# A change to a kernel

A Trainium2 kernel in raw Bass for eight cores. Each change is traced through the code before it is run; then its result is given, and at the end why.

## The inputs

From the reference program:

~~~python
kernel_name = 'mk_seq_preln_d1_jaxref_1024_8fc87c'
def setup_inputs(seed: int = 0):
    np.random.seed(seed)
    _w = jnp.asarray
    def _L0_attn_setup():
        import jax, jax.numpy as jnp
        import numpy as np
        import math
        N_HEADS, D_HEAD, D_MODEL = (16, 64, 1024)
        B, S = (4, 2048)
        NEG_MASK = -100000.0
        key = jax.random.key(seed)
        ks = jax.random.split(key, 9)
        bound = math.sqrt(6.0 / (D_MODEL + D_HEAD))
        def w(k):
            return jax.random.uniform(k, (N_HEADS, D_MODEL, D_HEAD), jnp.float32, -bound, bound)
        return {'x': jax.random.normal(ks[0], (B, S, D_MODEL), jnp.float32), 'Q_w': w(ks[1]), 'Q_b': jnp.zeros((N_HEADS, D_HEAD), jnp.float32), 'K_w': w(ks[2]), 'K_b': jnp.zeros((N_HEADS, D_HEAD), jnp.float32), 'V_w': w(ks[3]), 'V_b': jnp.zeros((N_HEADS, D_HEAD), jnp.float32), 'O_w': jax.random.uniform(ks[4], (N_HEADS, D_HEAD, D_MODEL), jnp.float32, -bound, bound), 'O_b': jnp.zeros((D_MODEL,), jnp.float32)}
    _L0_attn_in = _L0_attn_setup()
    def _L0_ffn_setup():
        import jax, jax.numpy as jnp
        import numpy as np
        B, S, D_MODEL, D_HIDDEN = (4, 2048, 1024, 4096)
        def act_quant(x):
            scale = 127.0 / jnp.clip(jnp.max(jnp.abs(x), axis=-1, keepdims=True), 1e-05)
            return jnp.clip(jnp.round(x * scale), -128, 127) / scale
        def weight_quant(w):
            scale = 1.0 / jnp.clip(jnp.mean(jnp.abs(w)), 1e-05)
            return jnp.clip(jnp.round(w * scale), -1, 1) / scale
        def bit_linear(x, w):
            xq = x + jax.lax.stop_gradient(act_quant(x) - x)
            wq = w + jax.lax.stop_gradient(weight_quant(w) - w)
            return jnp.einsum('bsd,hd->bsh', xq, wq)
        def depthwise_conv1d(x_bcl, w, b):
            y = jax.lax.conv_general_dilated(x_bcl, w, window_strides=(1,), padding=[(1, 1)], dimension_numbers=('NCH', 'OIH', 'NCH'), feature_group_count=x_bcl.shape[1])
            return y + b[None, :, None]
        key = jax.random.key(seed)
        ks = jax.random.split(key, 5)
        lim1 = 1.0 / np.sqrt(D_MODEL)
        lim2 = 1.0 / np.sqrt(D_HIDDEN)
        limc = 1.0 / np.sqrt(3.0)
        return {'x': jax.random.normal(ks[0], (B, S, D_MODEL), dtype=jnp.float32), 'w1': jax.random.uniform(ks[1], (D_HIDDEN, D_MODEL), jnp.float32, -lim1, lim1), 'conv_w': jax.random.uniform(ks[2], (D_HIDDEN, 1, 3), jnp.float32, -limc, limc), 'conv_b': jax.random.uniform(ks[3], (D_HIDDEN,), jnp.float32, -limc, limc), 'w2': jax.random.uniform(ks[4], (D_MODEL, D_HIDDEN), jnp.float32, -lim2, lim2)}
    _L0_ffn_in = _L0_ffn_setup()
    _d = {
        "L0_attn_x": _L0_attn_in["x"],
        "L0_attn_Q_w": _L0_attn_in["Q_w"],
        "L0_attn_Q_b": _L0_attn_in["Q_b"],
        "L0_attn_K_w": _L0_attn_in["K_w"],
        "L0_attn_K_b": _L0_attn_in["K_b"],
        "L0_attn_V_w": _L0_attn_in["V_w"],
        "L0_attn_V_b": _L0_attn_in["V_b"],
        "L0_attn_O_w": _L0_attn_in["O_w"],
        "L0_attn_O_b": _L0_attn_in["O_b"],
        "L0_ffn_w1": _L0_ffn_in["w1"],
        "L0_ffn_conv_w": _L0_ffn_in["conv_w"],
        "L0_ffn_conv_b": _L0_ffn_in["conv_b"],
        "L0_ffn_w2": _L0_ffn_in["w2"],
    }
    _x0 = _d["L0_attn_x"]
    _d["L0_attn_x"] = jax.random.normal(jax.random.fold_in(jax.random.key(seed), 1), (16, 2048, 1024), dtype=_x0.dtype)
    del _x0
    return _d
~~~

## The kernel

This version passes the check below. Parts that the changes do not touch are left out, as marked.

~~~python
import contextlib
import numpy as np
import concourse.bass as bass
import concourse.mybir as mybir
from concourse.bass_utils import run_bass_kernel_spmd
F32 = mybir.dt.float32
BF16 = mybir.dt.bfloat16
F16 = mybir.dt.float16
FP8 = mybir.dt.float8e4
AF = mybir.ActivationFunctionType
ALU = mybir.AluOpType
AX = mybir.AxisListType
# ... lines 13 to 25 left out
def plan_front(nseq, NP):
    NTL = nseq * NP
    NU = 4 * NTL
    NEVER = 1e9
    steps = [(t, hp, kc) for t in range(NTL) for hp in range(8) for kc in range(4 * (t % NP + 1))]
# ... lines 31 to 37 left out
    at = {}
# ... lines 39 to 41 left out
    for t in range(NTL):
        for u in range(4):
            if t >= 1:
                xf.append(("R", 4 * (t - 1) + u))
            if 4 * (t + 1) + u + 1 < NU:
                xf.append(("L", 4 * (t + 1) + u + 1))
    xf += [("R", 4 * (NTL - 1) + u) for u in range(4)]
    xf_slot = {what: k for k, what in enumerate(xf)}
    PIECES = dict(xT=1, K=8, Q=8, V=8, N=4, B=1, turn=1, O=9, xqT=1, OB=8, W=1)
    COST = dict(xT=0.6, K=0.225, Q=0.225, V=0.225, N=0.225, B=0.1, turn=0.35, O=0.225, xqT=0.75,
                OB=0.225, W=0.3)
    count = dict.fromkeys(PIECES, 0)
    HOP = 0.2
    def put(eng, item, dur, after=0.0):
        clock[eng] = max(clock[eng], after + HOP) + dur
        order[eng].append(item)
        return clock[eng]
    def when(time, fn):
        later.append((time, len(later) + 1e-3 * len(jobs), fn))
        later.sort(key=lambda e: e[0])
    def known(key, margin=HOP):
        return at.get(key, NEVER) + margin <= clock["pe"]
    def transfer(item, megabytes, after, margin, key=None):
        def start():
            clock["sp"] = max(clock["sp"], clock["pe"]) + 0.35
            clock["dma"] = max(clock["dma"], clock["sp"]) + megabytes / 0.17
            order["sp"].append(item)
            if key is not None:
                at[key] = clock["dma"] + 2.2
        when(after + margin, start)
    def load_rows(k, after):
        if k < len(xf):
            transfer(("xf", k), 0.524, max(after, 53.0) if k > XF_SLOTS else after, 0.8, ("xf", k))
    def rows_free(what, after):
        load_rows(xf_slot[what] + XF_SLOTS, after)
    def idle_piece():
        n = state["xm"]
        if n < NU and known(("rs1", n)) and (n == 0 or known(("xT", n - 1), 0.0)):
            state["xm"] += 1
            at["xm", n] = put("dve", ("xm", n), 0.85)
            rows_free(("L", n), at["xm", n])
            return True
        n = state["stats"]
        if n < min(NU, state["xm"] + 1) and known(("xf", xf_slot["L", n])):
            state["stats"] += 1
            end = put("dve", ("stats", n), 1.75)
            at["rs1", n] = put("pool", ("rs1", n), 1.0, end)
            return True
        n = state["quant"]
        if n < NU and known(("rs2", n)) and (n == 0 or known(("xqT", n - 1), 0.0)):
# ... lines 92 to 98 stand in the diff
            end = put("dve", (kind, i), 1.1 if kind == "min2" and i % 2 else 0.72)
            if kind == "min2" and i % 2:
                at["rs2", i // 2] = put("pool", ("rs2", i // 2), 1.0, end)
            return True
        w = state["ternb"]
        if w < TERN and known(("terna", w)):
            state["ternb"] += 1
            end = put("dve", ("ternb", w), 0.5)
            load_weight(SUMS + w + W_SLOTS, end)
            return True
        w = state["wsum"]
        if w < min(SUMS, state["pace"]) and known(("wl", w)):
            state["wsum"] += 1
            end = put("dve", ("wsum", w), 0.72)
            load_weight(w + W_SLOTS, end)
            return True
        return False
    def load_weight(w, after):
        if w < SUMS + TERN:
            transfer(("wload", w), 0.262, after, 0.8, ("wl", w))
    def idle_pool():
        w = state["terna"]
        if w < min(TERN, state["pace"] - SUMS) and known(("wl", SUMS + w)):
            state["terna"] += 1
            at["terna", w] = put("pool", ("terna", w), 1.55)
            return True
        return False
    def advance():
        while later and later[0][0] <= clock["pe"]:
            later.pop(0)[2]()
        while clock["dve"] <= clock["pe"] and idle_piece():
            pass
        while clock["pool"] <= clock["pe"] and idle_pool():
            pass
    def pe(item, dur, after=0.0):
        clock["pe"] = max(clock["pe"], after) + dur
        order["pe"].append(item)
        advance()
    def squares():
        while True:
            m = state["square"]
            if ("kq", m) not in at or m // 4 > state["ndone"]:
                return
            state["square"] = m + 1
            at["sq", m] = put("pool", ("sq", m), 1.06, at["kq", m])
    def finished(job, kind, n):
        t = clock["pe"]
        if kind == "xT":
            at["xT", n] = t
            at["xh", n] = put("dve", ("xh", n, job), 0.72, t)
        elif kind in "KQ":
            tile, oc = divmod(n, 8)
            eng = "dve" if (tile % NP == 0 and tile > 0) else "act"
            end = put(eng, (kind, n, job), 0.73, t)
            at["kq", 16 * tile + (8 if kind == "Q" else 0) + oc] = end
            when(end, squares)
        elif kind == "V":
            tile = n // 8
            put("act" if tile == 0 or tile % NP == 1 else "dve", ("V", n, job), 0.72, t)
        elif kind == "N":
            end = put("dve", ("N", n, job), 1.4 if n % 4 == 3 else 0.75, t)
            state["ndone"] = n + 1
            squares()
            if n % 4 == 3:
                def root():
                    end = put("pool", ("root", n // 4), 0.65)
                    when(end + HOP, diag)
                def diag():
                    at["dg", n // 4] = put("dve", ("bdiag", n // 4), 0.3)
                when(end + HOP, root)
        elif kind == "B":
            at["cb", n] = put("dve", ("cbias", n, job), 0.2, t)
        elif kind == "turn":
            at["tt", n] = put("dve", ("tt", n, job), 0.45, t)
        elif kind == "O":
            end = put("dve", ("x2", n, job), 0.72, t)
            at["O", n] = t
            halves.extend([("bn2", n), ("max2", n), ("min2", n)])
            if n % 2 == 1:
                rows_free(("R", n // 2), end)
                transfer(("x2", n // 2), 0.262, end, 0.5)
        elif kind == "xqT":
            at["xqT", n] = t
            end = put("dve", ("xqT", n, job), 0.75, t)
            if n % 2 == 1:
                transfer(("xq", n // 2), 0.524, end, 0.3)
        elif kind == "OB":
            at["OB", n] = put("dve", ("OB", n, job), 0.7, t)
# ... lines 187 to 189 left out
        elif kind == "W":
            put("dve", ("wscale", 0, job), 0.5, t)
    def ready(kind, n):
        if kind == "xT":
            return at.get(("xm", n), NEVER)
        if kind in "KQV":
# ... lines 196 to 200 left out
            if kind == "Q" and n >= Q_SLOTS:
                tp, hpp = divmod(n - Q_SLOTS, 8)
                if ("log", step_of[tp, hpp, 4 * (tp % NP) + 3]) not in at:
                    return NEVER
            if t >= NP and t % NP == 0:
# ... lines 206 to 218 left out
        if kind == "O":
            if ("OB", 1) not in at:
                return NEVER
            if n >= 4 and ("xq", n // 2 - 2) not in at:
# ... lines 223 to 225 left out
        if kind == "xqT":
            return at.get(("xq", n), NEVER)
# ... lines 228 to 234 left out
        kind, n = jobs[job]
# ... lines 236 to 242 left out
        for i, (kind, n) in enumerate(pend):
# ... lines 244 to 284 left out
    def attend(st):
# ... lines 286 to 290 left out
        if hp == 4 and kc == 4 * (t % NP):
            flush(lambda k, m: k == "V" and m < 8 * t + 8)
        cols = 8 if kc < 4 * (t % NP) else 8 - 2 * (kc - 4 * (t % NP))
        pe(("attend", st), 0.08 + 0.037 * cols)
        at["att", st] = clock["pe"]
        if kc == 4 * (t % NP) + 3:
            flush(lambda k, m: k == "turn" and m <= n - 2)
            at["av", n] = put("dve", ("norm", n), 1.0, clock["pe"])
            pend.insert(0, ("turn", n))
    def projections(q):
        return ([("N", 4 * q + i) for i in range(2)] + [("K", 8 * q + i) for i in range(8)]
                + [("B", q)] + [("N", 4 * q + i) for i in range(2, 4)]
                + [("Q", 8 * q + i) for i in range(8)] + [("V", 8 * q + i) for i in range(4 if q == NTL - 1 else 8)])
    heavy = [i for i, s in enumerate(steps) if 0 < s[0] < NP]
# ... lines 305 to 307 left out
    for t in range(-1, NTL):
        q = t + 1
        new = [("xT", 4 * q + u) for u in range(4)] if q < NTL and q != 1 else []
# ... lines 311 to 313 left out
        if t == NTL - 1:
            new = [("V", 8 * t + i) for i in range(4, 8)] + new
        if t == NP + 1:
# ... lines 317 to 319 left out
        if q < NTL and q != 1:
# ... lines 321 to 326 left out
        if t == NTL - 1:
            ahead_at = 4 * len(mine) // 8
        for j, st in enumerate(mine):
            hp, kc = steps[st][1:]
            o = max(0, kc - 4 * (t % NP))
            idle(exp_end.get(st - 2, 0.0) + 0.1)
            pe(("logits", st), 0.34 + (0.12 if kc >= 4 * (t % NP) else 0.0) - 0.07 * o)
            at["log", st] = clock["pe"]
            exp_end[st] = put("act", ("exp", st), (1.12, 0.91, 0.69, 0.48)[o],
                              max(clock["pe"], at["cb", t]))
            if t == NTL - 1 and j == ahead_at:
                transfer(("ahead", 0), 1.4, clock["pe"], 2.0)
# ... lines 339 to 343 left out
            if t == NTL - 1:
                state["pace"] = SUMS + TERN * (j + 1) // len(mine)
        if q < NTL:
            flush(lambda k, n: k == "O" or k in "KQ" and n < 8 * q + 8 or k == "N" and n < 4 * q + 4
                  or k == "B" and n <= q or k == "V" and n < 8 * q + (4 if q == NTL - 1 else 8))
    for st in range(len(steps) - LAG, len(steps)):
        attend(st)
    t = NTL - 1
    flush(lambda k, n: True)
    pend += [("xqT", 4 * t + u) for u in range(4)] + [("O", 8 * t + i) for i in range(8)]
    flush(lambda k, n: True)
    while later or halves or state["ternb"] < TERN:
        clock["pe"] += 0.2
        advance()
    return steps, jobs, order, xf, clock
def build_program(nseq, S):
    NP = S // 512
    NT = S // 128
    NCT = S // 512
    SP2 = S + 2
    XQ0 = 32
    nc = bass.Bass("TRN2", target_bir_lowering=False)
    t_x = nc.dram_tensor("x", [nseq, S, D], F32, kind="ExternalInput").ap()
    t_qw = nc.dram_tensor("qw", [128, 8192], F32, kind="ExternalInput").ap()
    t_kw = nc.dram_tensor("kw", [128, 8192], F32, kind="ExternalInput").ap()
    t_vw = nc.dram_tensor("vw", [128, 8192], F32, kind="ExternalInput").ap()
    t_ow = nc.dram_tensor("ow", [128, 8192], F32, kind="ExternalInput").ap()
    t_qb = nc.dram_tensor("qbias", [128, 8], F32, kind="ExternalInput").ap()
    t_kb = nc.dram_tensor("kbias", [128, 8], F32, kind="ExternalInput").ap()
    t_vb = nc.dram_tensor("vbias", [128, 8], F32, kind="ExternalInput").ap()
    t_ob = nc.dram_tensor("obias", [D], F32, kind="ExternalInput").ap()
    t_w1 = nc.dram_tensor("w1", [32, 128, D], F32, kind="ExternalInput").ap()
    t_cw = nc.dram_tensor("cw", [128, 96], F32, kind="ExternalInput").ap()
    t_cb = nc.dram_tensor("cb", [128, 32], F32, kind="ExternalInput").ap()
    t_w2 = nc.dram_tensor("w2", [32, 128, D], F32, kind="ExternalInput").ap()
    t_idb = nc.dram_tensor("ident_bf", [128, 128], BF16, kind="ExternalInput").ap()
    t_idh = nc.dram_tensor("ident_h", [128, 128], F16, kind="ExternalInput").ap()
    t_idf = nc.dram_tensor("ident_f32", [128, 128], F32, kind="ExternalInput").ap()
    t_id8 = nc.dram_tensor("ident_8", [8, 8], F32, kind="ExternalInput").ap()
    t_tri = nc.dram_tensor("trimask", [128, 128], BF16, kind="ExternalInput").ap()
    t_o8 = nc.dram_tensor("ones8s", [8, 128, 8], BF16, kind="ExternalInput").ap()
    t_out = nc.dram_tensor("out", [nseq, S, D], F32, kind="ExternalOutput").ap()
    t_x2s = nc.dram_tensor("x2_s", [nseq, S, D], BF16, kind="Internal").ap()
    t_xqs = nc.dram_tensor("xq_s", [nseq, 128, 8, S + 2 * XQ0], BF16, kind="Internal").ap()
    t_g1s = nc.dram_tensor("g1_s", [nseq, SP2], F32, kind="Internal").ap()
    es = contextlib.ExitStack()
    sem = lambda n: es.enter_context(nc.semaphore(n))
    sb = lambda n, shape, dt: es.enter_context(nc.sbuf_tensor(n, shape, dt))
    ident_bf = sb("c_idb", [128, 128], BF16)
    ones_sq = sb("c_oq", [128, 128], F32)
    mw = sb("c_mw", [128, 2], F32)
    sw = sb("c_sw", [128, 2], F32)
# ... lines 396 to 401 stand in the diff
    xhat = hold_c[:, :]
    held = hold_c[:, :].bitcast(F32)
    G1t, cw_t, cb_t, ident_f32 = held[:, 0:1028], held[:, 1028:1124], held[:, 1124:1156], held[:, 1156:1284]
    xt_loaded = (sem("xt_loaded0"), sem("xt_loaded1"))
    g1_loaded = (sem("g1_loaded0"), sem("g1_loaded1"))
    fc_loaded = sem("fc_loaded")
    steps, jobs, order, xf_order, _ = plan_front(nseq, NP)
    NU = nseq * NT
    es_a = contextlib.ExitStack()
    fa = lambda n, shape, dt: es_a.enter_context(nc.sbuf_tensor(n, shape, dt))
    OW = fa("a_ow", [128, 8192], BF16)
    K_sb = fa("a_k", [128, 8 * S], BF16)
    V_sb = fa("a_v", [128, NT * NH * 65], BF16)
    Q_sb = fa("a_q", [128, Q_SLOTS * 512], BF16)
    ptil = fa("a_pt", [128, 4 * 1024], BF16)
    atok = fa("a_at", [128, 2 * 512], BF16)
    attT = fa("a_tt", [128, TT_SLOTS * 512], BF16)
    xf = fa("a_xf", [128, XF_SLOTS * D], F32)
    xm = fa("a_xm", [128, D], BF16)
    x2 = fa("a_x2", [128, 2 * D], BF16)
    xq16 = fa("a_xq", [128, D], F16)
    xqT = fa("a_xt", [128, 8 * 256], BF16)
    sq = fa("a_sq", [128, 4 * 512], BF16)
    wst = fa("a_ws", [128, W_SLOTS * 512], F32)
    ob_bc = fa("a_ob", [128, D], BF16)
    ident_h = fa("a_idh", [128, 128], F16)
    trimask = fa("a_tri", [128, 128], BF16)
    ones8s = fa("a_o8", [128, 64], BF16)
    ones_b = fa("a_1b", [1, 128], BF16)
    id8 = fa("a_id8", [8, 8], F32)
    dg8 = fa("a_dg8", [8, 8], F32)
    qb_t = fa("a_qb", [128, 8], F32)
    kb_t = fa("a_kb", [128, 8], F32)
    vb_f = fa("a_vbf", [128, 8], F32)
    vb_t = fa("a_vb", [128, 8], BF16)
    Cb = fa("a_cb", [128, 16], F32)
    zrec = fa("a_zr", [128, 8], F32)
    nm = fa("a_nm", [8, 16], F32)
    bn1 = fa("a_bn1", [128, 24], F32)
    mv1 = fa("a_mv1", [128, 4], F32)
    ve1 = fa("a_ve1", [128, 2], F32)
    rs1 = fa("a_rs1", [128, 2], F32)
    bn2 = fa("a_bn2", [128, 24], F32)
    mv2 = fa("a_mv2", [128, 4], F32)
# ... lines 446 to 452 stand in the diff
    wsum = fa("a_wsm", [128, 130], F32)
    Lps = es_a.enter_context(nc.psum_tensor("a_lp", [128, 2048], F32))
    AVps = es_a.enter_context(nc.psum_tensor("a_av", [128, 1024], F32))
    Fps = es_a.enter_context(nc.psum_tensor("a_fp", [128, 1024], F32))
    ident_loaded = sem("ident_loaded")
    const_loaded = sem("const_loaded")
    w_loaded = [[sem(f"w_loaded_{n}{q}") for q in range(4)] for n in "kvqo"]
    ob_loaded = sem("ob_loaded")
    xf_loaded = [sem(f"xf_loaded{i}") for i in range(XF_SLOTS)]
    ws_loaded = [sem(f"ws_loaded{i}") for i in range(W_SLOTS)]
    consts_set = sem("consts_set")
    pads_set = sem("pads_set")
    vb_ready = sem("vb_ready")
    st1_ready = sem("st1_ready")
    ve1_ready = sem("ve1_ready")
    rs1_ready = sem("rs1_ready")
    xm_ready = sem("xm_ready")
    xT_ps = sem("xT_ps")
    xh_ready = sem("xh_ready")
    k_ps = sem("k_ps")
    k_out = sem("k_out")
    q_ps = sem("q_ps")
    q_out = sem("q_out")
    v_ps = sem("v_ps")
    v_out = sem("v_out")
    sq_ready = sem("sq_ready")
    n_ps = sem("n_ps")
    n_out = sem("n_out")
    bnd_sq = sem("bnd_sq")
    bnd_rt = sem("bnd_rt")
    bnd_dg = sem("bnd_dg")
    b_ps = sem("b_ps")
    cb_ready = sem("cb_ready")
    log_ps = sem("log_ps")
    pt_ready = sem("pt_ready")
    av_ps = sem("av_ps")
    zrec_done = sem("zrec_done")
    av_out = sem("av_out")
    tt_ps = sem("tt_ps")
    tt_ready = sem("tt_ready")
    o_ps = sem("o_ps")
    x2_ready = sem("x2_ready")
    st2_ready = sem("st2_ready")
    rs2_ready = sem("rs2_ready")
    xq_ready = sem("xq_ready")
    xqT_ps = sem("xqT_ps")
    xqT_out = sem("xqT_out")
    ob_ps = sem("ob_ps")
    ob_ready = sem("ob_ready")
    wsum_done = sem("wsum_done")
    wtot = sem("wtot")
    w_ps = sem("w_ps")
    wscale = sem("wscale")
    tern_clip = sem("tern_clip")
# ... lines 507 to 513 stand in the diff
        return Fps[:, (job % 2) * 512:(job % 2 + 1) * 512]
    def bank_bf(job):
        return bank_of(job).bitcast(BF16)
    def eviction_of(job):
        kind, n = jobs[job]
        done = dict(xT=xh_ready, K=k_out, Q=q_out, V=v_out, N=n_out, B=cb_ready, turn=tt_ready,
                    O=x2_ready, xqT=xqT_out, OB=ob_ready, W=wscale)[kind]
        return done, n + 1
    def wait_xf(engine, what):
        k = xf_slot[what]
        engine.wait_ge(xf_loaded[k % XF_SLOTS], 16 * (k // XF_SLOTS + 1))
    def xf_at(what):
        k = xf_slot[what] % XF_SLOTS
        return k * D
    def q_at(t, hp):
        return (8 * t + hp) % Q_SLOTS * 512
    def w_unit(w):
        src = t_w1 if w < 64 else t_w2
        return src[w % 64 // 2, :, (w % 2) * 512:(w % 2 + 1) * 512]
    with nc.Block() as block:
        @block.sync
        def _(sync):
            def load_xf(k):
                kind, n = xf_order[k]
                if k == XF_SLOTS + 1:
                    sync.wait_ge(w_loaded[1][3], 16)
                if k >= XF_SLOTS:
                    before, m = xf_order[k - XF_SLOTS]
                    if before == "L":
                        sync.wait_ge(xm_ready, m + 1)
                    else:
                        sync.wait_ge(x2_ready, 2 * m + 2)
                s, u = divmod(n, NT)
                sync.dma_start(out=xf[:, (k % XF_SLOTS) * D:(k % XF_SLOTS + 1) * D],
                               in_=t_x[s, u * 128:(u + 1) * 128, :]).then_inc(xf_loaded[k % XF_SLOTS], 16)
            def load_weight(w):
                b = w % W_SLOTS
                if w < W_SLOTS:
                    sync.wait_ge(ob_ready, 2)
                elif w < SUMS + W_SLOTS:
                    sync.wait_ge(wsum_done, w - W_SLOTS + 1)
                else:
                    sync.wait_ge(tern_done, w - SUMS - W_SLOTS + 1)
                sync.dma_start(out=wst[:, b * 512:(b + 1) * 512],
                               in_=w_unit(w % SUMS)).then_inc(ws_loaded[b], 16)
            def load_ahead():
                sync.wait_ge(k_ps, 8 * nseq * NP)
                sync.wait_ge(q_ps, 8 * nseq * NP)
                sync.wait_ge(v_ps, 8 * nseq * NP)
                sync.dma_start(out=cw_t, in_=t_cw[:, :]).then_inc(fc_loaded, 16)
                sync.dma_start(out=cb_t, in_=t_cb[:, :]).then_inc(fc_loaded, 16)
                sync.dma_start(out=ident_f32, in_=t_idf[:, :]).then_inc(fc_loaded, 16)
                sync.wait_ge(pad_stored, 16 * 3 * nseq)
# ... lines 567 to 573 stand in the diff
                s, u = divmod(n, NT)
                sync.wait_ge(x2_ready, 2 * n + 2)
                sync.dma_start(out=t_x2s[s, u * 128:(u + 1) * 128, :],
                               in_=x2[:, (n % 2) * D:(n % 2 + 1) * D]).then_inc(x2_spilled[n % 2], 16)
            def spill_xq(pair):
                s, v = divmod(pair, NT // 2)
# ... lines 580 to 591 stand in the diff
                sync.wait_ge(pads_set, 1)
                for s in range(nseq):
                    for col in (XQ0 - 1, XQ0 + S):
                        sync.dma_start(out=t_xqs[s, :, :, col:col + 1], in_=zpad[:, :, None],
                                       allow_slow_non_contiguous=True).then_inc(pad_stored, 16)
                    sync.dma_start(out=bass.AP(t_g1s.tensor, s * SP2, [[1, 1], [SP2 - 1, 2]]),
                                   in_=zpadf[0:1, 0:2],
                                   allow_slow_non_contiguous=True).then_inc(pad_stored, 16)
            sync.dma_start(out=ident_bf[:, :], in_=t_idb[:, :]).then_inc(ident_loaded, 16)
            for k in range(XF_SLOTS):
                load_xf(k)
            for item in order["sp"]:
                kind, n = item
                if kind == "xf" and n >= XF_SLOTS:
                    load_xf(n)
                    if n == XF_SLOTS:
                        output_bias()
                elif kind == "wload":
                    if n == 0:
                        pads()
                    load_weight(n)
                elif kind == "ahead":
                    load_ahead()
                elif kind == "x2":
# ... lines 616 to 627 stand in the diff
            def logits(st):
                t, hp, kc = steps[st]
                p = t % NP
                Lp = Lps[:, (st % 2) * 1024:(st % 2 + 1) * 1024]
                o = max(0, (kc - 4 * p) * 128)
                qo = q_at(t, hp)
                if st >= 2:
                    pe.wait_ge(pt_ready, st - 1)
                if kc == 0:
                    pe.wait_ge(q_out, 8 * t + hp + 1)
                    pe.wait_ge(k_out, 8 * t + hp + 1)
                for hh in range(2):
                    h = pe.matmul(Lp[:, hh * 512 + o:(hh + 1) * 512],
                                  K_sb[64 * hh:64 * hh + 64, hp * S + kc * 128:hp * S + (kc + 1) * 128],
                                  Q_sb[64 * hh:64 * hh + 64, qo + o:qo + 512],
                                  start=True, stop=True, tile_position=(64 * hh, 0))
                if kc >= 4 * p:
                    if st == 0:
                        pe.wait_ge(consts_set, 1)
                    for hh in range(2):
                        h = pe.matmul(Lp[:, hh * 512 + o:hh * 512 + o + 128],
                                      trimask[:, :], ident_bf[:, :],
                                      start=False, stop=True, skip_group_check=True)
                h.then_inc(log_ps, 1)
            def attend(st):
                t, hp, kc = steps[st]
                p = t % NP
                pb = (st % 4) * 1024
                n = 8 * t + hp
                pe.wait_ge(pt_ready, st + 1)
                if kc == 0 and n >= 1:
                    pe.wait_ge(av_out, n)
                if hp % 4 == 0 and kc >= 4 * p:
                    pe.wait_ge(v_out, 8 * t + hp + kc - 4 * p + 1)
                for hh in range(2):
                    for qs in range(max(0, kc - 4 * p), 4):
                        vo = (kc * NH + 2 * hp + hh) * 65
                        h = pe.matmul(AVps[:, hh * 512 + qs * 65:hh * 512 + qs * 65 + 65],
                                      ptil[:, pb + hh * 512 + qs * 128:pb + hh * 512 + (qs + 1) * 128],
                                      V_sb[:, vo:vo + 65],
                                      start=(kc == 0 and qs == 0), stop=(kc == 4 * p + qs),
                                      skip_group_check=True)
                if kc == 4 * p + 3:
                    h.then_inc(av_ps, 1)
            def turn_x(job, n):
                bank = bank_bf(job)
                pe.wait_ge(xm_ready, n + 1)
                if n == 0:
# ... lines 676 to 740 left out
            def turn_xq(job, n):
                bank = bank_of(job).bitcast(F16)
                pe.wait_ge(xq_ready, n + 1)
# ... lines 744 to 776 left out
                    keys_queries(job, n, piece, KW, w_loaded[0], k_ps)
                elif kind == "Q":
                    keys_queries(job, n, piece, QW, w_loaded[2], q_ps)
                elif kind == "V":
                    values(job, n, piece)
                elif kind == "N":
                    lengths(job, n, piece)
                elif kind == "B":
                    spread_bound(job, n)
                elif kind == "turn":
                    turn_att(job, n)
                elif kind == "O" and piece == 8:
                    add_bias(job, n)
                elif kind == "O":
                    project(job, n, piece)
                elif kind == "xqT":
                    turn_xq(job, n)
                elif kind == "OB":
                    output_bias(job, n, piece)
                elif kind == "W":
                    weight_totals(job)
        @block.scalar
        def _(act):
            def exponent(st):
                t, hp, kc = steps[st]
                o = max(0, (kc - 4 * (t % NP)) * 128)
                if hp == 0 and kc == 0:
                    act.wait_ge(cb_ready, t + 1)
                act.wait_ge(log_ps, st + 1)
                act.activation(
                    ptil[:, (st % 4) * 1024:(st % 4 + 1) * 1024].rearrange(
                        "p (h q) -> p h q", h=2)[:, :, o:512],
                    Lps[:, (st % 2) * 1024:(st % 2 + 1) * 1024].rearrange(
                        "p (h q) -> p h q", h=2)[:, :, o:512],
                    AF.Exp, scale=0.125, bias=Cb[:, (t % 2) * 8 + hp:(t % 2) * 8 + hp + 1]).then_inc(pt_ready, 1)
            def keys_out(n, job):
                t, oc = divmod(n, 8)
                act.wait_ge(k_ps, n + 1)
                act.activation(K_sb[:, oc * S + (t % NP) * 512:oc * S + (t % NP + 1) * 512], bank_of(job),
                               AF.Identity, bias=kb_t[:, oc:oc + 1]).then_inc(k_out, 1)
            def queries_out(n, job):
                t, oc = divmod(n, 8)
                act.wait_ge(q_ps, n + 1)
                act.activation(Q_sb[:, q_at(t, oc):q_at(t, oc) + 512], bank_of(job),
                               AF.Identity, bias=qb_t[:, oc:oc + 1]).then_inc(q_out, 1)
            def values_out(n, job):
                t, r = divmod(n, 8)
                half, u = divmod(r, 4)
                act.wait_ge(v_ps, n + 1)
# ... lines 826 to 831 stand in the diff
            act.dma_start(out=ident_h[:, :], in_=t_idh[:, :]).then_inc(const_loaded, 16)
            act.dma_start(out=id8[:, :], in_=t_id8[:, :]).then_inc(const_loaded, 16)
            act.dma_start(out=qb_t[:, :], in_=t_qb[:, :]).then_inc(const_loaded, 16)
            act.dma_start(out=kb_t[:, :], in_=t_kb[:, :]).then_inc(const_loaded, 16)
            act.dma_start(out=vb_f[:, :], in_=t_vb[:, :]).then_inc(const_loaded, 16)
            act.wait_ge(const_loaded, 112)
            for item in order["act"]:
                if item[0] == "exp":
                    exponent(item[1])
                elif item[0] == "K":
                    keys_out(*item[1:])
                elif item[0] == "Q":
# ... lines 844 to 849 stand in the diff
            def row_scale(n):
                b = n % 2
                gp.wait_ge(st1_ready, n + 1)
                gp.tensor_tensor(ve1[:, b:b + 1], mv1[:, 2 * b + 1:2 * b + 2], pw[:, 1:2],
                                 ALU.add).then_inc(ve1_ready, 1)
                gp.wait_ge(ve1_ready, n + 1)
                gp.tensor_tensor(rs1[:, b:b + 1], ve1[:, b:b + 1], pw[:, 0:1], ALU.pow).then_inc(rs1_ready, 1)
            def row_scale2(n):
                b = n % 2
                gp.wait_ge(st2_ready, n + 1)
                gp.tensor_tensor(ve2[:, b:b + 1], mv2[:, 2 * b + 1:2 * b + 2], pw[:, 1:2], ALU.add)
                gp.drain()
                gp.tensor_tensor(rs2[:, b:b + 1], ve2[:, b:b + 1], pw[:, 0:1], ALU.pow).then_inc(rs2_ready, 1)
            def square(m):
                t, r = divmod(m, 16)
                w, oc = divmod(r, 8)
                if w == 0:
                    gp.wait_ge(k_out, 8 * t + oc + 1)
                    src = K_sb[:, oc * S + (t % NP) * 512:oc * S + (t % NP + 1) * 512]
                else:
                    gp.wait_ge(q_out, 8 * t + oc + 1)
                    src = Q_sb[:, q_at(t, oc):q_at(t, oc) + 512]
                if m >= 4:
                    gp.wait_ge(n_ps, m // 4)
                gp.tensor_tensor(sq[:, (m % 4) * 512:(m % 4 + 1) * 512], src, src,
                                 ALU.mult).then_inc(sq_ready, 1)
            def root(t):
                gp.wait_ge(bnd_sq, t + 1)
                gp.tensor_tensor(nm[:, 13:14], nm[:, 12:13], pw[0:8, 2:3], ALU.pow).then_inc(bnd_rt, 1)
            def ternary_clip(w):
                b = (SUMS + w) % W_SLOTS
                st = wst[:, b * 512:(b + 1) * 512]
                gp.wait_ge(ws_loaded[b], 16 * ((SUMS + w) // W_SLOTS + 1))
                if w == 0:
                    gp.wait_ge(wscale, 1)
                gp.tensor_scalar(st, st, sw[:, 0:1], MAGIC, ALU.mult, ALU.add)
                gp.drain()
                gp.tensor_scalar(st, st, MAGIC + 1.0, MAGIC - 1.0, ALU.min, ALU.max).then_inc(tern_clip, 1)
            gp.memset(pw[:, 0:1], -0.5)
            gp.memset(pw[:, 1:2], EPS)
            gp.memset(pw[:, 2:3], 0.5)
            gp.memset(zpadf[:, :], 0.0)
            gp.memset(zpad[:, :], 0.0).then_inc(pads_set, 1)
            gp.drain()
            gp.wait_ge(const_loaded, 112)
            for i, W, t_w in ((0, KW, t_kw), (2, QW, t_qw), (1, VW, t_vw)):
                for q in range(4):
                    gp.dma_start(out=W[:, q * 2048:(q + 1) * 2048],
# ... lines 898 to 914 left out
        def _(ve):
# ... lines 916 to 936 left out
            def keys_out(n, job):
                t, oc = divmod(n, 8)
                ve.wait_ge(k_ps, n + 1)
                ve.tensor_scalar(K_sb[:, oc * S + (t % NP) * 512:oc * S + (t % NP + 1) * 512], bank_of(job),
# ... lines 941 to 946 left out
            def values_out(n, job):
# ... lines 948 to 950 left out
                ve.tensor_copy(V_sb.rearrange("p (kt h e) -> p kt h e", kt=NT, h=NH)
                               [:, (t % NP) * 4 + u, 8 * half:8 * half + 8, 0:64],
                               bank_of(job).rearrange("p (h d) -> p h d", h=8)).then_inc(v_out, 1)
            def lengths_out(n, job):
                t, g = divmod(n, 4)
                p = t % NP
# ... lines 957 to 991 left out
            def add_x(i, job):
# ... lines 993 to 997 left out
                if n >= 2 and half == 0:
                    ve.wait_ge(x2_spilled[n % 2], 16 * (n // 2))
                    ve.wait_ge(xq_ready, n - 1)
# ... lines 1001 to 1021 left out
            def quantise(n):
# ... lines 1023 to 1036 left out
                ve.tensor_scalar(g1col[:, n:n + 1], c(6), 1.0 / 127.0, None, ALU.mult)
# ... lines 1038 to 1044 left out
                ve.tensor_scalar(xq16[:, :], x2[:, b * D:(b + 1) * D], c(8), c(9),
                                 ALU.mult, ALU.subtract).then_inc(xq_ready, 1)
# ... lines 1047 to 1072 left out
            def ternary_out(w):
                b = (SUMS + w) % W_SLOTS
                ve.wait_ge(tern_clip, w + 1)
                if w == 0:
                    ve.wait_ge(q_ps, 8 * nseq * NP)
                    ve.wait_ge(k_ps, 8 * nseq * NP)
# ... lines 1079 to 1136 left out
    NTL = nseq * NCT
    NG = NTL * 32
# ... lines 1139 to 1171 left out
    w1_ps = sem("w1_ps")
    h_ready = sem("h_ready")
    dg_ready = sem("dg_ready")
    conv_ps = sem("conv_ps")
    silu_out = sem("silu_out")
    tap_mid = sem("tap_mid")
    tap_two = sem("tap_two")
    tap_sum = sem("tap_sum")
    abs_out = sem("abs_out")
    mx_acc = sem("mx_acc")
    mx_ready = sem("mx_ready")
    mx_ps = sem("mx_ps")
    mx_used = sem("mx_used")
    s2_diag = sem("s2_diag")
    s2_ps = sem("s2_ps")
    s2_ready = sem("s2_ready")
    hs_ready = sem("hs_ready")
    hq_ready = sem("hq_ready")
    w2_ps = sem("w2_ps")
    fin_done = sem("fin_done")
    out_stored = (sem("out_stored0"), sem("out_stored1"))
    def place(G):
        if G < 32 and G % 4 >= 2:
            return ops, (G % 2) * 1024
        return hps, (G % 2) * 1024
    def off(C):
        return C >= OFF_FROM and C % 32 in OFF_HC
    off_before = [0]
    for C in range(NG):
        off_before.append(off_before[-1] + off(C))
    def on_before(C):
        return C - off_before[C]
    def tap(C):
        return taps[:, off_before[C] % 2 * 512:off_before[C] % 2 * 512 + 512]
    with nc.Block() as block:
        @block.sync
        def _(sync):
            def load_unit(u):
                if u >= 4:
                    sync.wait_ge(wu_ready, u - 3)
                sync.dma_start(out=wst[:, (u % 4) * 1024:(u % 4 + 1) * 1024],
                               in_=t_w2[u]).then_inc(wu_loaded[u % 4], 16)
            def load_tile(T):
                s, t = divmod(T, NCT)
                b = T % 2
                if T >= 2:
                    sync.wait_ge(w1_ps, 32 * (T - 1))
                    sync.wait_ge(h_ready, 32 * (T - 1))
# ... lines 1220 to 1225 stand in the diff
                        g1_loaded[b], 16)
            def load_x2(P):
                T, half = divmod(P, 2)
                s, t = divmod(T, NCT)
                if P >= 2:
                    sync.wait_ge(fin_done, 4 * (P - 1))
                for vv in range(2):
                    k = 2 * (P % 2) + vv
                    u = 4 * t + 2 * half + vv
                    sync.dma_start(out=x2t[:, k * D:(k + 1) * D],
                                   in_=t_x2s[s, u * 128:(u + 1) * 128, :]).then_inc(x2_loaded[k], 16)
            def store_out(P):
                T, half = divmod(P, 2)
                s, t = divmod(T, NCT)
                for vv in range(2):
                    u = 4 * t + 2 * half + vv
                    sync.wait_ge(fin_done, 4 * P + 2 * vv + 2)
                    sync.dma_start(out=t_out[s, u * 128:(u + 1) * 128, :],
                                   in_=obuf[:, vv * D:(vv + 1) * D]).then_inc(out_stored[vv], 16)
            for u in range(4):
                load_unit(u)
            for G in range(NG + LAG + 18):
                T, hc = divmod(G, 32)
                for u in w2_units_of(G):
                    if u + 4 < 32:
                        load_unit(u + 4)
                if hc == 5 and T + 1 < NTL:
                    load_tile(T + 1)
                P = (G - 46) // 16
                if G >= 46 and (G - 46) % 16 == 0 and P < 2 * NTL:
                    load_x2(P)
                P = (G - 54) // 16
                if G >= 54 and (G - 54) % 16 == 0 and P < 2 * NTL:
                    store_out(P)
            sync.wait_ge(out_stored[0], 32 * NTL)
            sync.wait_ge(out_stored[1], 32 * NTL)
        @block.tensor
        def _(pe):
            def w1_chunk(G):
                T, hc = divmod(G, 32)
                bank, po = place(G)
                xo = (T % 2) * 4112
                if hc == 0:
                    pe.wait_ge(xt_loaded[T % 2], 16 * (T // 2 + 1))
                if G >= 34 and off(G - 2):
                    pe.wait_ge(h_ready, G - 1)
                elif G >= 34:
                    pe.wait_ge(silu_out, G - 1)
# ... lines 1274 to 1336 left out
            for G in range(NG + LAG):
# ... lines 1338 to 1342 left out
                if hc == 2 and 1 <= T <= NTL:
                    max_turn(T - 1, (G - 1) % 2)
                if hc == 3 and 1 <= T <= NTL:
# ... lines 1346 to 1411 left out
        def _(ve):
# ... lines 1413 to 1515 left out
            for G in range(NG + LAG + 1):
                T, hc = divmod(G, 32)
                P = (G - 54) // 16
                if G >= 54 and (G - 54) % 16 == 0 and P < 2 * NTL:
# ... lines 1520 to 1525 left out
                quant = T >= 1 and 5 <= hc < 21 and T <= NTL
# ... lines 1527 to 1530 left out
                if hc == 1 and 1 <= T <= NTL:
                    max_join(T - 1)
                if hc == 2 and 1 <= T <= NTL:
                    scale_cols(T - 1, (G - 1) % 2)
                if hc == 3 and 1 <= T <= NTL:
# ... lines 1536 to 1545 left out
def _get_nc(nseq, S):
    key = (nseq, S)
    if key not in _CACHE:
        _CACHE[key] = build_program(nseq, S)
    return _CACHE[key]
def kernel(L0_attn_x, L0_attn_Q_w, L0_attn_Q_b, L0_attn_K_w, L0_attn_K_b,
# ... lines 1552 to 1555 left out
    B, S, _ = x.shape
    ncores = 8
    nseq = B // ncores
    nc = _get_nc(nseq, S)
# ... lines 1560 to 1590 left out
    for i in range(ncores):
        m = dict(common)
        m["x"] = np.ascontiguousarray(x[i * nseq:(i + 1) * nseq])
# ... lines 1594 to 1598 left out
~~~

## The check

Each version is built for the chip and then run in the instruction-level simulator with its race detector on. The run must end, and the outputs must be finite and agree with the reference within bounds. A version can fail by a data race, a semaphore race, a deadlock, NaN or inf, wrong values, a read of memory that it has not written, or a refusal by the build. The simulator fills memory that was never written with NaN and refuses most reads of bytes that still belong to an earlier tile. The race detector takes semaphore waits and drains, with what follows from them, as order. Queue order serves between TensorE's matmuls and transposes, except in the row-tile case below; on another engine it does not order a compute instruction's write after an earlier compute instruction's read, whatever the distance. It also counts as data races, when nothing orders them, two engines on one PSUM bank and 32-partition quadrant, reads included; two matmuls from different row tiles of one tiling mode into one bank and quadrant; and two Pool instructions in which different Q7 cores both read or both write the same 16 partitions, the cores being counted from each operand's start partition. A wait on an engine's compute instruction covers its earlier compute instructions. Most reads of SBUF or PSUM bytes last written under another tensor's name are refused, padding included.

## Change 1, to the kernel above

~~~diff
--- before.py
+++ after.py
@@ -92,7 +92,7 @@
             state["quant"] += 1
             at["xq", n] = put("dve", ("quant", n), 2.4)
             if n % 4 == 3:
-                transfer(("g1", n // 4), 0.05, at["xq", n], 1.0)
+                when(at["xq", n] + 4.0, lambda: put("act", ("g1", n // 4), 0.4))
             return True
         if halves:
             kind, i = halves.pop(0)
@@ -396,6 +396,7 @@
     hold_w = sb("h_w", [128, 16384], BF16)
     hold_x = sb("h_x", [128, 8224], BF16)
     hold_c = sb("h_c", [128, 4096], BF16)
+    g1col = sb("a_g1", [128, nseq * S // 128], F32)
     QW, KW, VW = hold_w[:, 0:8192], hold_w[:, 8192:16384], hold_x[:, 0:8192]
     w1q = hold_w[:, :].bitcast(FP8)
     xqt = hold_x[:, :]
@@ -446,7 +447,6 @@
     ve2 = fa("a_ve2", [128, 2], F32)
     rs2 = fa("a_rs2", [128, 2], F32)
     qc = fa("a_qc", [128, 20], F32)
-    g1col = fa("a_g1", [128, NU], F32)
     pw = fa("a_pw", [128, 3], F32)
     zpad = fa("a_zp", [128, 8], BF16)
     zpadf = fa("a_zpf", [1, 2], F32)
@@ -507,7 +507,7 @@
     tern_done = sem("tern_done")
     x2_spilled = [sem(f"x2_spilled{i}") for i in range(2)]
     xq_spilled = sem("xq_spilled")
-    g1_spilled = sem("g1_spilled")
+    g1_spilled = [sem(f"g1_spilled{T}") for T in range(nseq * NP)]
     pad_stored = sem("pad_stored")
     xf_slot = {what: k for k, what in enumerate(xf_order)}
     def bank_of(job):
@@ -567,7 +567,8 @@
                 sync.wait_ge(xq_spilled, 16 * 3)
                 sync.dma_start(out=xqt[:, 0:4112].rearrange("p (c t) -> p c t", c=8),
                                in_=t_xqs[0, :, :, XQ0 - 1:XQ0 + 513]).then_inc(xt_loaded[0], 16)
-                sync.wait_ge(g1_spilled, 16 * 2)
+                sync.wait_ge(g1_spilled[0], 16)
+                sync.wait_ge(g1_spilled[1], 16)
                 sync.dma_start(out=G1t[:, 0:514],
                                in_=t_g1s[0:1, 0:514].broadcast_to([128, 514])).then_inc(g1_loaded[0], 16)
             def spill_x2(n):
@@ -580,12 +581,6 @@
                 sync.wait_ge(xqT_out, 2 * pair + 2)
                 sync.dma_start(out=t_xqs[s, :, :, XQ0 + v * 256:XQ0 + (v + 1) * 256],
                                in_=xqT.rearrange("p (c t) -> p c t", c=8)).then_inc(xq_spilled, 16)
-            def spill_g1(T):
-                s, t = divmod(T, NP)
-                sync.wait_ge(xq_ready, 4 * T + 4)
-                sync.dma_start(out=t_g1s[s, 1 + 512 * t:1 + 512 * (t + 1)].rearrange("(u p) -> p u", p=128),
-                               in_=g1col[:, 4 * T:4 * T + 4],
-                               allow_slow_non_contiguous=True).then_inc(g1_spilled, 16)
             def output_bias():
                 sync.dma_start(out=wst[:, 0:D], in_=t_ob[None, :].broadcast_to([128, D])).then_inc(ob_loaded, 16)
             def pads():
@@ -616,12 +611,9 @@
                     spill_x2(n)
                 elif kind == "xq":
                     spill_xq(n)
-                elif kind == "g1":
-                    spill_g1(n)
             for i in range(2):
                 sync.wait_ge(x2_spilled[i], 16 * (NU // 2))
             sync.wait_ge(xq_spilled, 16 * (NU // 2))
-            sync.wait_ge(g1_spilled, 16 * nseq * NP)
             sync.wait_ge(pad_stored, 16 * 3 * nseq)
         @block.tensor
         def _(pe):
@@ -826,6 +818,12 @@
                 act.copy(V_sb.rearrange("p (kt h e) -> p kt h e", kt=NT, h=NH)
                          [:, (t % NP) * 4 + u, 8 * half:8 * half + 8, 0:64],
                          bank_of(job).rearrange("p (h d) -> p h d", h=8)).then_inc(v_out, 1)
+            def spill_g1(T):
+                s, t = divmod(T, NP)
+                act.wait_ge(xq_ready, 4 * T + 4)
+                act.dma_start(out=t_g1s[s, 1 + 512 * t:1 + 512 * (t + 1)].rearrange("(u p) -> p u", p=128),
+                               in_=g1col[:, 4 * T:4 * T + 4],
+                               allow_slow_non_contiguous=True).then_inc(g1_spilled[T], 16)
             act.dma_start(out=trimask[:, :], in_=t_tri[:, :]).then_inc(const_loaded, 16)
             act.dma_start(out=ones8s.rearrange("p (hp j) -> p hp j", hp=8),
                            in_=t_o8.rearrange("hp p j -> p hp j")).then_inc(const_loaded, 16)
@@ -844,6 +842,8 @@
                     queries_out(*item[1:])
                 elif item[0] == "V":
                     values_out(*item[1:])
+                elif item[0] == "g1":
+                    spill_g1(item[1])
             act.drain()
         @block.gpsimd
         def _(gp):
@@ -1220,6 +1220,8 @@
                 sync.dma_start(
                     out=xqt[:, b * 4112:(b + 1) * 4112].rearrange("p (c t) -> p c t", c=8),
                     in_=t_xqs[s, :, :, XQ0 - 1 + t * 512:XQ0 + 513 + t * 512]).then_inc(xt_loaded[b], 16)
+                for near in range(T, min(T + 2, NTL)):
+                    sync.wait_ge(g1_spilled[near], 16)
                 sync.dma_start(
                     out=G1t[:, b * 514:(b + 1) * 514],
                     in_=t_g1s[s:s + 1, t * 512:t * 512 + 514].broadcast_to([128, 514])).then_inc(
~~~

### Trace

**1. The diff, hunk by hunk.**
- Planner: the `transfer(("g1", n // 4), ...)` on `order["sp"]` becomes a timed `put("act", ("g1", n // 4), 0.4)`.
- `g1col` leaves `es_a` (front only) for `es`, as `sb("a_g1", [128, nseq * S // 128], F32)`.
- `g1_spilled` turns from one semaphore into a list of `nseq * NP`.
- `load_ahead` waits on `g1_spilled[0]` and `[1]`, 16 each, in place of 32 on one.
- `spill_g1` leaves the sync block, with its dispatch and the closing wait `16 * nseq * NP`.
- The scalar block gains `spill_g1` and a dispatch branch.
- The second block's `load_tile` gains waits on `g1_spilled[near]`.

**2. Sizes.** B = 16 on eight cores gives nseq = 2. S = 2048 gives NP = NCT = 4, NT = 16, NU = 32, SP2 = 2050 and eight tiles. The list has semaphores 0 to 7. `g1col` is 32 fp32, 128 bytes a partition, the same as `[128, NU]`.

**3. Planner closure.** Does the lambda see a later `n`? `n = state["quant"]` is a local of `idle_piece`. The branch runs `when(...)` and then `return True`, so that call never rebinds `n`. For n = 3, 7, ..., 31 the items are ("g1", 0) to ("g1", 7). Is the last one emitted? The final flush needs `xqT` 31, whose `ready` asks for `at["xq", 31]`, so quant 31 has been placed by then. The loop `while later or halves or ...` runs until every timed entry is popped. All eight items reach `order["act"]`.

**4. Dispatch.** The scalar loop tests "exp", "K", "Q", "V" and now "g1", and calls `spill_g1(item[1])` with the tile number. The sync loop loses its branch, and no `transfer` of kind "g1" is left. The names match.

**5. Can the new wait on the scalar queue deadlock?** `act.wait_ge(xq_ready, 4 * T + 4)` stalls every later exponent until quant 4T+3 has run. A cycle would need that quant to depend on a scalar item behind g1. The planner appends g1 4.0 after it has appended the quant. The quant's own inputs come earlier still: the quant is offered only when `known(("rs2", n))` and `known(("xqT", n - 1), 0.0)` hold, and `rs2` follows the two `min2` halves, which follow the O job. Vector items ahead of the quant are also appended before it.

For T = 0 the wait is 4, met by quants 0 to 3. For T = 3 it is 16, met by quant 15. For T = 7 it is 32, met by quant 31, after which the vector queue needs nothing from g1. Vector items do wait on sync DMAs through `x2_spilled`. Can a sync item ahead of such a spill wait on g1? Only "ahead" does, and step 6 takes it.

**6. load_ahead.** It is planned at `t == NTL - 1`, tile 7. It needs the spills of tiles 0 and 1, that is quants up to 7. The O jobs are gated by `("xq", n // 2 - 2)`, and each flush at a tile's end includes kind O, so quants of units 0 to 7 precede the last tile by far. Items g1 0 and 1 therefore stand early in `order["act"]`, and what they wait for (`xq_ready` 8) does not depend on the sync queue past "ahead". The wait returns.

Tile 0 reads `t_g1s[0, 0:514]`: column 0 is a pad, columns 1 to 512 are tile 0, and 513 is the first of tile 1. The pad is covered by `pad_stored` 16 * 3 * nseq = 96. The others are covered by the two waits. The Trainium skill's DMA page says only the full 16 means that all data landed, and asks for one semaphore per in-flight transfer; each list entry has exactly one DMA.

**7. The source of the spill.** Does the DMA read `g1col` after its writers? `quantise` writes `g1col[:, n:n + 1]` and later raises `xq_ready` from the write of `xq16`, on the same engine; the check lets a wait on an engine's compute instruction cover its earlier compute instructions. Tile T reads columns 4T to 4T+3, and later quants write other columns. No overwrite is possible.

**8. Legality of the scalar DMA.** It runs SBUF fp32 to DRAM fp32, with no cast, accumulate or transpose, so a queue on ScalarE may issue it. It has 128 × 4 short runs over 16 engines, far below 65,535 descriptors each. The destination for t = 3 ends at 1 + 2048 = 2049, below SP2 = 2050, and spares the pad at 2049.

**9. The block boundary.** The front's closing waits no longer cover g1, and `act.drain()` does not promise that a DMA has landed. Can the second block's tensors overwrite `g1col` while the last spill reads it? That would be the fault if it had stayed in `es_a`. It now lives in `es`, whose tensors (`hold_w`, `hold_x`, `hold_c`) persist, so nothing is placed over it. The semaphores come from `sem`, also on `es`, so they stay allocated.

**10. Readers in the second block.** `load_tile(T)` is called for T = 1 to 7 (`T + 1 < NTL` at hc 5).
- T = 1 reads columns 512 to 1025: the last of tile 0, all of tile 1, the first of tile 2. It waits on 1 and 2; tile 0 was awaited by the same sync engine in `load_ahead`.
- T = 3 reads 1536 to 2049: the last of tile 2, tile 3 and the pad. It waits on 3 and 4. Entry 4 is not needed but arrives. Tile 2 was awaited at T = 1 and T = 2.
- T = 4 starts sequence 1: pad, tile 4, first of tile 5; it waits on 4 and 5.
- T = 7 has `range(7, 8)` and waits on 7; tile 6 was awaited at T = 6.

The pads were awaited at the front's end. Every read has its three possible writers ordered, and every spill is awaited by the end.

**11. Semaphore races.** Each entry rises once, from 0 to 16, by one DMA, and every wait asks for 16. No printed line clears it. Repeated waits at a reached value are harmless.

**12. Space and count.** The front total is unchanged. The second block has 128 bytes less; its allocations are left out, so that total cannot be formed. Seven semaphores are added. The front names about 70 plus its two slot lists, and the printed second-block names are about two dozen; some names are left out.

**13. A changed plan.** Removing the sync cost and adding 0.4 on ACT shifts the order of other items. The printed waits are derived from item indices and slot numbers, so they follow the items through a shift. Part of the planner and of the PE code is left out, which leaves a small doubt.

**14. Weighing.** No fault was found. The riskiest new access is the last spill, in flight across the block boundary: its source is closed by `g1col = sb(...)`, and its destination by `sync.wait_ge(g1_spilled[near], 16)` before the broadcast read. The forecast is a pass, the remaining doubt lying in the unseen second-block space and the shifted plan.

Verdict before the run: it passes the check (chance of passing: 88 in 100).

### Result

The version passed the check. It also gave the right result on a Trainium2 chip.

## Why change 1 passed

A near version failed with a semaphore race:

~~~text
SemaphoreRace: SP (I-580) waits for semaphore $179 g1_spilled >= 32, which can be met by Activation (I-12556) (incremented it to 16), Activation (I-12731) (incremented it to 32) and also by Activation (I-13318) (incremented it to 80), Activation (I-13493) (incremented it to 96): on hardware the wait may pass after either.
~~~

From that version to this one:

~~~diff
--- before.py
+++ after.py
@@ -508,5 +508,5 @@
     x2_spilled = [sem(f"x2_spilled{i}") for i in range(2)]
     xq_spilled = sem("xq_spilled")
-    g1_spilled = sem("g1_spilled")
+    g1_spilled = [sem(f"g1_spilled{T}") for T in range(nseq * NP)]
     pad_stored = sem("pad_stored")
     xf_slot = {what: k for k, what in enumerate(xf_order)}
@@ -568,5 +568,6 @@
                 sync.dma_start(out=xqt[:, 0:4112].rearrange("p (c t) -> p c t", c=8),
                                in_=t_xqs[0, :, :, XQ0 - 1:XQ0 + 513]).then_inc(xt_loaded[0], 16)
-                sync.wait_ge(g1_spilled, 16 * 2)
+                sync.wait_ge(g1_spilled[0], 16)
+                sync.wait_ge(g1_spilled[1], 16)
                 sync.dma_start(out=G1t[:, 0:514],
                                in_=t_g1s[0:1, 0:514].broadcast_to([128, 514])).then_inc(g1_loaded[0], 16)
@@ -823,5 +824,5 @@
                 act.dma_start(out=t_g1s[s, 1 + 512 * t:1 + 512 * (t + 1)].rearrange("(u p) -> p u", p=128),
                                in_=g1col[:, 4 * T:4 * T + 4],
-                               allow_slow_non_contiguous=True).then_inc(g1_spilled, 16)
+                               allow_slow_non_contiguous=True).then_inc(g1_spilled[T], 16)
             act.dma_start(out=trimask[:, :], in_=t_tri[:, :]).then_inc(const_loaded, 16)
             act.dma_start(out=ones8s.rearrange("p (hp j) -> p hp j", hp=8),
@@ -1220,5 +1221,6 @@
                     out=xqt[:, b * 4112:(b + 1) * 4112].rearrange("p (c t) -> p c t", c=8),
                     in_=t_xqs[s, :, :, XQ0 - 1 + t * 512:XQ0 + 513 + t * 512]).then_inc(xt_loaded[b], 16)
-                sync.wait_ge(g1_spilled, 16 * min(T + 2, NTL))
+                for near in range(T, min(T + 2, NTL)):
+                    sync.wait_ge(g1_spilled[near], 16)
                 sync.dma_start(
                     out=G1t[:, b * 514:(b + 1) * 514],
~~~

The change is most exposed in how waits on tile spills are counted. Eight `spill_g1` DMAs are now issued from the scalar queue, and nothing there waits for one to land before the next is issued. The Trainium skill's DMA page states that completion is not FIFO per issuing engine, and that a semaphore shared by DMAs in flight can be filled by a later one's increments.

The near version kept one `g1_spilled`, and `load_ahead` waited for `16 * 2`. The message says that this wait, `g1_spilled >= 32`, can be met by Activation I-12556 and I-12731, which bring the count to 16 and 32, and also by I-13318 and I-13493, at 80 and 96. The latter are likely the spills of tiles 4 and 5, by the count in steps of 16. The sum then does not prove that tiles 0 and 1 are in DRAM when `t_g1s[0:1, 0:514]` is read.

This version raises `g1_spilled[T]` in exactly one DMA per tile, and every wait asks 16 of a named entry. `load_ahead` names 0 and 1. `load_tile` names `range(T, min(T + 2, NTL))`, and tile T - 1 has already been awaited on the same sync queue. No other increment can meet any of these waits.

A second risk, the last spill crossing the block boundary, is closed by moving `g1col` to `es`.

The trace in hindsight. The forecast was right. Steps 6 and 11 decided it: one DMA and one full count of 16 per list entry, which is exactly what separates this version from the near one. Steps 9 and 10 closed the boundary and the neighbouring columns. Step 5 rested on the planner's append order, with parts of the planner and of the vector code left out; the run, which ended, settles that no deadlock follows. Step 12 left the second block's space open and step 13 the shifted plan; the passing build and run settle both for this shape.

To carry over. When DMAs that can be in flight together move to another queue and share a semaphore, check whether a later transfer's increments could meet an earlier wait; here one semaphore per tile, each waited to its full 16, closes it.
